# Graph layer: edge and node MLPs, degree-scaled sums, RMS and layer normalisation

A Trainium2 kernel in raw Bass, and a series of changes to it. Each change is traced through the code, then its result is given.

The edge phase handles 98 batches of four 128-edge tiles. Pool gathers rows of `x` into the 40-slot ring `xs`, tensor runs the edge MLP and the degree counts in PSUM banks, vector forms messages and running sums, and scalar scales these sums and stores them in `sums_d`. Pool reloads the sums in blocks of 16 tiles, scatters them into `agg_d`, and adds the partial sums left at the end of each of the seven groups with `join`. The node phase runs over blocks of 2048 rows in steps of four tiles: a node MLP on `x` plus the sums, RMS scaling, a residual and layer normalisation into `on`, which sync and scalar store. Each engine runs its own stream, and explicit semaphores with computed counts order everything, with `Count` standing for a batch or step number inside a hardware loop.

## The inputs

The reference program's inputs, by name, type and shape:

~~~text
x: float32 [100000, 128]
src: int32 [50000]
dst: int32 [50000]
edge_attr_64: float32 [50000, 64]
L0_gnn_W1n: float32 [128, 128]
L0_gnn_b1n: float32 [128]
L0_gnn_W2n: float32 [128, 128]
L0_gnn_b2n: float32 [128]
L0_gnn_W1e: float32 [64, 128]
L0_gnn_b1e: float32 [128]
L0_gnn_W2e: float32 [128, 128]
L0_gnn_b2e: float32 [128]
L0_gnn_gin_eps: float32 []
L0_gnn_rms_w: float32 [128]
~~~

## The kernel

This version passes the check below. Parts that the changes do not touch are left out, as marked.

~~~python
import concourse.bass as bass
from concourse import mybir
from contextlib import ExitStack
class Count:
    def __init__(self, i, per, base):
        self.i, self.per, self.base = i, per, base
    def __add__(self, k):
        return Count(self.i, self.per, self.base + k)
    def __sub__(self, k):
        return Count(self.i, self.per, self.base - k)
    def __mul__(self, k):
        return Count(self.i, self.per * k, self.base * k)
    def __floordiv__(self, k):
        assert self.per % k == 0
        return Count(self.i, self.per // k, self.base // k)
    def value(self):
        return self.i * self.per + self.base
def build(nc, x, src, dst, edge_attr, W1n, b1n, W2n, b2n, W1e, b1e, W2e, b2e, gin_eps, rms_w, out):
    f32 = mybir.dt.float32
    bf16 = mybir.dt.bfloat16
    f16 = mybir.dt.float16
    i32 = mybir.dt.int32
    ALU = mybir.AluOpType
    ACT = mybir.ActivationFunctionType
    AXIS = mybir.AxisListType
    P = 128
    N, D = x.shape
    E, ED = edge_attr.shape
    RMS_EPS = 1.1920929e-07
    EPS_FLOOR = 1e-12
    LN_EPS = 1e-05
    TB = 4
    W = TB * P
    G, GB = 7, 14
    GT = GB * TB
    BATCHES = G * GB
    T = BATCHES * TB
    PAD = T * P - E
    PAD_P, PAD_K = PAD // GT, PAD % GT
    assert 0 < PAD < GT * P and PAD_K > 0 and PAD_P + 1 <= 16
    NO_NODE = 2 * N
    XS, XF = 40, 8
    SR = 4
    EB, ER = 2, 4
    LB = 4
    DR = 4
    TEMPS = 8
    SKIP = 1000000.0
    BIG = 65536.0
    RB = 4 * TB
    RELOADS = -(-T // RB)
    PAIR, JOIN_LAG = 2, 10
    JOINS = [(q + 1) * PAIR * GB + JOIN_LAG for q in range((G - 1) // PAIR)]
    assert (G - 1) % PAIR == 0 and JOINS[-1] < BATCHES - 1
    HIGH = -(-N // P)
    assert HIGH % 2 == 0
    PICK = HIGH // 2
    DIGIT = 2048
    assert E < 65504 and (N + P) * 2 < 2 ** 24
    BN = 16
    ROWS = P * BN
    SPB = BN // TB
    BLOCKS = -(-N // ROWS)
    STEPS = SPB * BLOCKS
    STARTS = [max(N - ROWS * (i + 1), 0) for i in range(BLOCKS)]
    LAST_P = STARTS[-2] // BN
    assert STARTS[-2] % BN == 0 and 96 < LAST_P < P
    XR, AR = 4, 4
    RR, ZR = 4, 16
    OUT_LAG = 6
    OR = 4
    SPLIT = BLOCKS - 4
    LONE, ROUND = 34, SPB * XR
    BOTH = LONE + 4 * ROUND
    SA, SF = BOTH - 7, BOTH - 18
    agg_d = nc.dram_tensor("agg_scratch", (N + P, D), f32)
    agg_rows = agg_d[:, :]
    low_d = nc.dram_tensor("src_low_scratch", (T * P,), f16)
    ends_d = nc.dram_tensor("ends_scratch", (3 * G * P,), f32)
    sums_d = nc.dram_tensor("sums_scratch", (BATCHES * P, TB * D), f32)
    with ExitStack() as ctx:
        def sb(name, shape, dt=f32):
            return ctx.enter_context(nc.sbuf_tensor(name, shape, dt))
        def sem(name):
            return ctx.enter_context(nc.semaphore(name))
        def sems(name, n):
            return [sem(f"{name}{i}") for i in range(n)]
        ident = sb("ident", [P, P])
# ... lines 89 to 112 left out
        starts_f = sb("starts_f", [1, BLOCKS])
        waits_f = sb("waits_f", [1, BLOCKS])
        waits_i = sb("waits_i", [1, BLOCKS], i32)
        counting = ctx.enter_context(ExitStack())
        def sb(name, shape, dt=f32):
            return counting.enter_context(nc.sbuf_tensor(name, shape, dt))
# ... lines 119 to 124 left out
        def sb(name, shape, dt=f32):
            return ctx.enter_context(nc.sbuf_tensor(name, shape, dt))
# ... lines 127 to 131 left out
        def sb(name, shape, dt=f32):
            return early.enter_context(nc.sbuf_tensor(name, shape, dt))
# ... lines 134 to 171 left out
        def groups(a):
            return a.rearrange("p (r k) -> p r k", r=G)
# ... lines 174 to 176 left out
        def sb(name, shape, dt=f32):
            return digits.enter_context(nc.sbuf_tensor(name, shape, dt))
# ... lines 179 to 184 left out
        def sb(name, shape, dt=f32):
            return setting.enter_context(nc.sbuf_tensor(name, shape, dt))
# ... lines 187 to 189 left out
        def sb(name, shape, dt=f32):
            return early.enter_context(nc.sbuf_tensor(name, shape, dt))
# ... lines 192 to 198 left out
        def sb(name, shape, dt=f32):
            return persistent.enter_context(nc.sbuf_tensor(name, shape, dt))
# ... lines 201 to 222 left out
        ps = [ctx.enter_context(nc.psum_tensor(f"bank{i}", [P, 512], f32)) for i in range(8)]
# ... lines 224 to 279 left out
        weighed = sem("weighed")
        summed = sem("summed")
        scaled_ready = sem("scaled_ready")
        stored = sems("stored", SR)
        reloaded = sems("reloaded", 2)
        scattered = sems("scattered", 2)
        tails_in = sems("tails_in", len(JOINS))
        fin_summed = sem("fin_summed")
        fin_scaled = sem("fin_scaled")
        fin_added = sem("fin_added")
        xn_in = sems("xn_in", XR)
        ag_in = sems("ag_in", AR)
        out_sent = sems("out_sent", OR)
        cT_done = sem("cT_done")
# ... lines 294 to 319 left out
        def at(n):
            return n.value() if isinstance(n, Count) else n
        def need(eng, s, value):
            assert not isinstance(value, Count) or value.base > 0
            if not (isinstance(value, int) and value <= 0):
                eng.wait_ge(s, at(value))
        def run(eng, first, rounds, unroll, step):
            with eng.Fori(0, rounds) as i:
                for u in range(first, first + unroll):
                    step(Count(i, unroll, u), u)
            return first + rounds * unroll
        def apart(eng, passed):
            eng.sem_inc(passed, 1)
        def live(n, total):
            return not isinstance(n, int) or 0 <= n < total
        def column(a, t):
            return a[:, bass.ds(at(t), 1)]
        CONSTS = 9
        ZERO_FIRST, ZERO_MORE, ZERO_THEN = 8, 14, 20
        ZERO_AHEAD = len(agg_zeroed)
        ZERO_BLOCKS = N // ROWS
        ZERO_DMAS = ZERO_BLOCKS + 2
        ZERO_REST = (N + P - ZERO_BLOCKS * ROWS) // BN
        assert (N + P - ZERO_BLOCKS * ROWS) % BN == 0 and 112 < ZERO_REST < P
        SRC_REST, DST_LOADS, WEIGHTS = G - 2 + 3, G - 2 + 6, 8
        COUNTS = (0, 1, 6, 7)
        FIN_LAG = 6
        def of_edge(r, p=0, k=0):
            return (G - 1 - r) * GT * P - PAD + p * GT + k
        def runs_of(edges, at_edge, rows, n):
            return bass.AP(edges.tensor, at_edge, [[GT, rows], [1, n]])
        def stores(s, batches):
            return 16 * len(range(s, batches, SR))
        def scatters(q):
            return sum(t % GT < GT - 1 for k in range(q % 2, q, 2) for t in range(k * RB, min((k + 1) * RB, T)))
        def in_group_order(a, i):
            return a[STARTS[i]:STARTS[i] + ROWS, :].rearrange("(p c) d -> p c d", p=P)
        def late(B):
            return isinstance(B, int) and B >= BLOCKS - 2
        def scaled_steps(n, u, lag, near):
            if not isinstance(n, int) or n < STEPS + 4:
                return [(n - lag, u - lag)] if live(n - lag, STEPS) else []
            def reached(i):
                return min(STEPS + 4 - lag + 2 * (i - STEPS - 4), i - near)
            return [(m, m) for m in range(reached(n), min(reached(n + 1), STEPS))]
        def act_tiles(m, w):
            B = m // SPB
            return (2, 3) if w < SF or isinstance(B, int) and (SPLIT <= B < BLOCKS - 2 or B == BLOCKS - 1) else (3,)
        def main_tiles(m, w):
            B = m // SPB
            return (0, 1) if w < SF or isinstance(B, int) and B >= SPLIT else (0, 1, 2)
        def late_tiles(B):
            return (2,) if B == BLOCKS - 2 else (0, 1)
        MAIN = STEPS - SPB
        def place(m, u):
            B, w = m // SPB, u // SPB
            return B, w % XR, (w + 1) % AR, u % SPB * TB
        def store_step(eng, k):
            B, o, c = BLOCKS - 1, (BLOCKS - 1) % OR, k * TB
            eng.wait_ge(on_late, SPB + k + 1)
            eng.wait_ge(on_act, B * SPB + k + 1)
            rows = out[0:STARTS[-2], :].rearrange("(p c) d -> p c d", c=BN)
            eng.dma_start(rows[0:96, c:c + TB, :], on[0:96, o, c:c + TB, :]).then_inc(out_sent[o], 16)
            eng.dma_start(rows[96:LAST_P, c:c + TB, :], on[96:LAST_P, o, c:c + TB, :]).then_inc(out_sent[o], 16)
        @block.sync
        def _(sp):
# ... lines 386 to 396 left out
            def zero(first, last):
                for k in range(first, min(last, ZERO_BLOCKS)):
                    need(sp, agg_zeroed[k % ZERO_AHEAD], 16 * (k // ZERO_AHEAD))
                    sp.dma_start(agg_d[k * ROWS:(k + 1) * ROWS, :].rearrange("(p c) d -> p c d", p=P),
                                 zeros[:, :, :]).then_inc(agg_zeroed[k % ZERO_AHEAD], 16)
            zero(0, 2)
            for o, i in ((w1e[:, :], W1e), (w2e[:, :], W2e), (w1n[:, :], W1n), (w2n[:, :], W2n),
# ... lines 404 to 420 left out
            def row_loads(q):
                n = min(LB, BATCHES - q * LB) * W
                need(sp, picks_ready, (q - 1) * LB)
                sp.dma_start(lowq[:, q % 2, 0:n],
                             low_d[q * LB * W:q * LB * W + n].rearrange("(o c) -> o c", o=1).partition_broadcast(P)
                             ).then_inc(lowq_in[q % 2], 16)
            def edge_loads(c):
                s, r, k, n = c % ER, c * EB // GB, c * EB * TB % GT, EB * TB * ED
                def rows(lo, hi, skip):
                    sp.dma_start(ea[lo:hi, s, skip:, :].rearrange("p t d -> p (t d)"),
                                 bass.AP(edge_attr.tensor, of_edge(r, lo, k + skip) * ED,
                                         [[GT * ED, hi - lo], [1, n - skip * ED]])).then_inc(ea_in[s], 16)
                need(sp, eaT_done, (c - ER + 1) * EB)
                if r < G - 1:
                    rows(0, P, 0)
                else:
                    assert PAD_K == EB * TB
                    rows(PAD_P + (k == 0), P, 0)
# ... lines 439 to 443 left out
            zero(ZERO_THEN, ZERO_BLOCKS)
            rest = agg_d[ZERO_BLOCKS * ROWS:N + P, :]
            sp.dma_start(rest[0:112 * BN, :].rearrange("(p c) d -> p c d", p=112), zeros[0:112, :, :]
                         ).then_inc(agg_zeroed[ZERO_BLOCKS % ZERO_AHEAD], 16)
            sp.dma_start(rest[112 * BN:ZERO_REST * BN, :], zeros[0:(ZERO_REST - 112) * BN, 0, :]
                         ).then_inc(agg_zeroed[(ZERO_BLOCKS + 1) % ZERO_AHEAD], 16)
            def tail_loads(q):
                for s in range(SR):
                    sp.wait_ge(stored[s], stores(s, (q + 1) * PAIR * GB))
                sp.dma_start(tails[:, q * PAIR:(q + 1) * PAIR, :],
                             bass.AP(sums_d, (((q * PAIR + 1) * GB - 1) * P * TB + TB - 1) * D,
                                     [[TB * D, P], [GB * P * TB * D, PAIR], [1, D]])).then_inc(tails_in[q], 16)
            for c in range(4, BATCHES // EB):
                edge_loads(c)
                if c % 2 == 0 and c // 2 * LB < BATCHES:
                    row_loads(c // 2)
                if c * EB + EB in JOINS:
                    tail_loads(JOINS.index(c * EB + EB))
            def load_x(i):
                need(sp, z_ready, (i - XR + 1) * SPB)
                sp.dma_start(xn[:, i % XR, :, :], in_group_order(x, i)).then_inc(xn_in[i % XR], 16)
            def load_sums(i):
                joins = sp.value_load(waits_i[0:1, i:i + 1], min_val=16, max_val=16 * G)
                need(sp, cT_done, (i - AR + 1) * SPB)
                sp.wait_ge(fin_added, joins)
                sp.dma_start(ag[:, (i + 1) % AR, :, :], in_group_order(agg_d, i)).then_inc(ag_in[(i + 1) % AR], 16)
            sp.wait_ge(waits_ready, 1)
            sp.wait_ge(msg_ready, XS + XS)
            for k in range(ZERO_AHEAD):
                sp.wait_ge(agg_zeroed[k], 16 * len(range(k, ZERO_DMAS, ZERO_AHEAD)))
            for i in range(XR):
                load_x(i)
# ... lines 476 to 478 left out
            for i in range(BLOCKS + OUT_LAG):
# ... lines 480 to 487 left out
                elif C >= 0:
                    sp.wait_ge(on_main, (C + 1) * SPB)
                    sp.wait_ge(on_act, (C + 1) * SPB)
                    if late(C):
                        sp.wait_ge(on_late, SPB)
                    sp.dma_start(in_group_order(out, C), on[:, o, :, :]).then_inc(out_sent[o], 16)
            for o in range(OR):
                blocks = len(range(o, BLOCKS, OR))
                sp.wait_ge(out_sent[o], 16 * (blocks + (2 * SPB - 1) * int((BLOCKS - 1) % OR == o)))
        @block.gpsimd
        def _(pool):
# ... lines 499 to 509 left out
            COUNT_LEAD, MIX_LEAD = 16, 3
            def gather(b):
                if b == XS - TEMPS:
                    pool.wait_ge(lists_ready, 1)
                if b < XS - TEMPS:
                    need(pool, counted, min(BATCHES, b * TB - COUNT_LEAD))
                elif b < XS:
                    need(pool, m_done, b - (XS - TEMPS) - MIX_LEAD)
                else:
                    pool.wait_ge(msg_ready, b - XS + 1)
                if b * TB == GT:
                    pool.wait_ge(src_rest, 16 * SRC_REST)
                need(pool, xs_in[b % XF], b // XF * 16 * TB)
                for j in range(TB):
                    t = b * TB + j
                    pool.indirect_dma_start(out=xs[:, b % XS, j, :], out_offset=None, in_=x,
                                            in_offset=bass.IndirectOffsetOnAxis(ap=src_x[:, t:t + 1], axis=0)
                                            ).then_inc(xs_in[b % XF], 16)
            def refill(q):
                batches = min((q + 1) * RB, T) // TB
                for s in range(SR):
                    pool.wait_ge(stored[s], stores(s, batches))
                need(pool, scattered[q % 2], 16 * scatters(q))
                n = batches - q * RB // TB
                pool.dma_start(reload[:, q % 2, 0:n * TB, :].rearrange("p (b j) d -> p b (j d)", j=TB),
                               bass.AP(sums_d, q * P * RB * D, [[TB * D, P], [P * TB * D, n], [1, TB * D]])
                               ).then_inc(reloaded[q % 2], 16)
            def scatter(t):
                q, c = t // RB, t % RB
                if c == 0:
                    pool.wait_ge(reloaded[q % 2], 16 * (q // 2 + 1))
                if t % GT < GT - 1:
                    pool.indirect_dma_start(out=agg_rows,
                                            out_offset=bass.IndirectOffsetOnAxis(ap=sca_i[:, t:t + 1], axis=0),
                                            in_=reload[:, q % 2, c, :], in_offset=None,
                                            bounds_check=N - 1, oob_is_err=False).then_inc(scattered[q % 2], 16)
                if c == RB // 2 and q + 1 < RELOADS:
                    refill(q + 1)
            def last_block(r):
                return ((r + 1) * GT - 1) // RB
            def join(r):
                for k in (last_block(r), last_block(r) - 1):
                    pool.wait_ge(scattered[k % 2], 16 * scatters(k + 2))
                pool.wait_ge(fin_scaled, r + 1)
                need(pool, fin_added, 16 * r)
                pool.indirect_dma_start(out=agg_rows, out_offset=bass.IndirectOffsetOnAxis(ap=fin_i[:, r:r + 1], axis=0),
                                        in_=joined[:, r, :], in_offset=None, bounds_check=N + P - 1,
                                        oob_is_err=True, compute_op=ALU.add).then_inc(fin_added, 16)
            def scatter_and_join(t):
                scatter(t)
                for r in range(G - 1):
                    if t == (last_block(r) + 1) * RB + 3:
                        join(r)
            for b in range(4):
                gather(b)
            pool.iota(low_i[:, :], pattern=[[P, 2]], base=0, channel_multiplier=1).then_inc(consts, 1)
            pool.iota(fin_no_i[:, :], pattern=[[1, 1]], base=N, channel_multiplier=1).then_inc(consts, 1)
            pool.iota(starts_i[:, :], pattern=[[-ROWS, BLOCKS]], base=N - ROWS, channel_multiplier=0).then_inc(consts, 1)
            pool.memset(ones_b[:, :], 1.0).then_inc(consts, 1)
            pool.memset(step_m[:, :], 0.0).then_inc(step_set, 1)
# ... lines 570 to 573 left out
            for k, (fill, base) in enumerate(((0.5, 0), (-0.5, 1), (0.5, 1 - P))):
                pool.wait_ge(step_set, 3 + k)
                pool.affine_select(out=step_m[:, :], in_=step_m[:, :], compare_op=ALU.not_equal, fill=fill, base=base,
                                   pattern=[[-1, P]], channel_multiplier=1).then_inc(step_set, 1)
            for b in range(4, XS):
                gather(b)
            for b in range(XS, BATCHES):
                gather(b)
            for k in range(ZERO_AHEAD):
                pool.wait_ge(agg_zeroed[k], 16 * len(range(k, ZERO_DMAS, ZERO_AHEAD)))
            refill(0)
            for t in range(T):
                scatter_and_join(t)
            join(G - 1)
            def node_step(n, u):
                m, w = n - 6, u - 6
                if live(m, STEPS):
                    _, xsl, _, h = place(m, w)
                    pool.wait_ge(rms_ready, at(m + 1))
                    pool.wait_ge(z_ready, at(m - 1))
                    apart(pool, pool_passed)
                    for j in range(TB):
                        last = pool.tensor_scalar(xsc[:, w % 2, j, :], xn[:, xsl, h + j, :], rms[:, w % 4, j:j + 1], 1.0,
                                                  ALU.mult, ALU.mult)
                    last.then_inc(xsc_ready, 1)
                for m, w in scaled_steps(n, u, 18, 15):
                    if not SF <= w < MAIN:
                        continue
                    v, B, o, h = w % ZR, m // SPB, w // SPB % OR, w % SPB * TB
                    if h == 0:
                        pool.wait_ge(mean_ready, at(B + 1))
                        pool.wait_ge(rstd_ready, at(B + 1))
                        pool.wait_ge(out_sent[o], at(B // OR * 16))
                        apart(pool, pool_passed)
                    for j in main_tiles(m, w):
                        last = pool.tensor_scalar(on[:, o, h + j, :], z[:, v, j, :],
                                                  neg_mean[:, v // SPB, h + j:h + j + 1],
                                                  rstd[:, v // SPB, h + j:h + j + 1], ALU.add, ALU.mult)
                    last.then_inc(on_main, 1)
            node_step(BOTH - 1, BOTH - 1)
            pool.wait_ge(mean_ready, SF // SPB + 1)
            pool.wait_ge(rstd_ready, SF // SPB + 1)
            pool.wait_ge(on_main, SF)
            for n in range(run(pool, BOTH, 6, ROUND, node_step), STEPS + 15):
                node_step(n, n)
        @block.scalar
        def _(act):
            for r in range(1, G - 1):
                act.dma_start(dst_x[:, r, :], runs_of(dst, of_edge(r) - 1, P, GT + 2)).then_inc(dst_in, 16)
            act.wait_ge(dst_padded, 1)
# ... lines 624 to 652 left out
            def take_inputs(b, u):
                act.wait_ge(eaT_done, at(b + 1))
                need(act, h_done, b - 1)
                act.activation(eaT[:, u % 2, :], ps[2][0:ED, :], ACT.Copy).then_inc(eaT_ready, 1)
            def join_scale(r, bank, k):
                act.activation(joined[:, r, :], bank[:, k * D:(k + 1) * D], ACT.Copy, scale=fin_dd[:, r:r + 1]
                               ).then_inc(fin_scaled, 1)
            def edge_step(b, u):
                if live(b, BATCHES):
                    act.wait_ge(h_done, at(b + 1))
                    need(act, m_done, b - 1)
                    act.activation(he[:, u % 2, :], ps[3][:, :], ACT.Relu, bias=b1e_c[:, 0:1]).then_inc(h_ready, 1)
                m, s = b - 6, (u - 6) % SR
                if live(m, BATCHES):
                    act.wait_ge(scaled_ready, at(m + 1))
                    act.dma_start(sums_d[:, :].rearrange("(b p) c -> b p c", p=P)[bass.ds(at(m), 1), :, :].rearrange(
                        "b p c -> p (b c)"), scaled[:, s, :, :].rearrange("p j d -> p (j d)")).then_inc(stored[s], 16)
                m, s = b - 3, (u - 3) % 2
                if live(m, BATCHES):
                    act.wait_ge(msg_ready, at(m + 1))
                    act.wait_ge(ds_ready, at(m + 1))
                    need(act, summed, (m - 1) * TB)
                    for j in range(TB):
                        last = act.activation(weights[:, s, j, :], msg[:, s, j, :], ACT.Copy, scale=ds[:, s, j:j + 1])
                    last.then_inc(weighed, 1)
                if live(b + 1, BATCHES):
                    take_inputs(b + 1, u + 1)
                m, w = b - 2, u - 2
                if live(m, BATCHES):
                    act.wait_ge(deg_ready, at(m + 1))
                    act.activation(ds[:, w % 2, :], deg[:, w % DR, :], ACT.Sqrt).then_inc(ds_ready, 1)
                m, w = b - 5, u - 5
                if live(m, BATCHES):
                    need(act, stored[w % SR], m // SR * 16)
                    act.wait_ge(summed, at((m + 1) * TB))
                    for j in range(TB):
                        last = act.activation(scaled[:, w % SR, j, :], sums[:, w % 2, j, :], ACT.Copy,
                                              scale=column(dd, m * TB + j))
                    last.then_inc(scaled_ready, 1)
            act.wait_ge(dd_scaled, 1)
            act.wait_ge(wts_in, 16 * WEIGHTS)
            take_inputs(0, 0)
            for b in range(BATCHES + 6):
                edge_step(b, b)
                if b in JOINS:
                    q = JOINS.index(b)
                    act.wait_ge(fin_summed, PAIR * (q + 1))
                    for k in range(PAIR):
                        join_scale(q * PAIR + k, ps[3], k)
            act.wait_ge(fin_summed, G)
            join_scale(G - 1, ps[7], 0)
            def root_variance(k, c):
                act.wait_ge(variance_ready, at(k + 1))
                need(act, rstd_ready, k - 1)
                act.activation(spread[:, c % 2, :], variance[:, c % 2, :], ACT.Sqrt, bias=ln_eps[:, 0:1],
                               scale=1.0 / D).then_inc(spread_ready, 1)
            def node_step(n, u):
                m, s = n - 6, (u - 6) % 4
                if live(m, STEPS):
                    act.wait_ge(ssq_ready, at(m + 1))
                    need(act, z_ready, m - 3)
                    act.activation(rms[:, s, :], ssq[:, (u - 6) // SPB % 4, s * TB:s * TB + TB], ACT.Sqrt,
                                   bias=rms_eps[:, 0:1], scale=1.0 / D).then_inc(rms_ready, 1)
                m, s = n - 2, (u - 2) % 2
                if live(m, STEPS):
                    act.wait_ge(cT_done, at(m + 1))
                    need(act, hn_done, m - 1)
                    act.activation(cT[:, s, :], ps[s][:, :], ACT.Copy).then_inc(cT_ready, 1)
                m, s = n - 3, (u - 3) % 2
                if live(m, STEPS):
                    act.wait_ge(hn_done, at(m + 1))
                    need(act, o_done, m - 1)
                    act.activation(hn[:, s, :], ps[2 + s][:, :], ACT.Relu, bias=b1n_c[:, 0:1]).then_inc(hn_ready, 1)
                k, c = (n - 16) // SPB, (u - 16) // SPB
                if u % SPB == 0 and live(k, BLOCKS) and not late(k):
                    root_variance(k, c)
                k, c = (n - 14) // SPB, (u - 14) // SPB
                if u % SPB == 2 and late(k) and k < BLOCKS:
                    root_variance(k, c)
                m, w = n - 5, u - 5
                if live(m, STEPS):
                    s = w % 4
                    act.wait_ge(res_ready, at(m + 1))
                    if s == 0:
                        need(act, variance_ready, m // SPB - 3)
                    for j in range(TB):
                        last = act.activation(squares[:, s % 2, j, :], res[:, s, j, :], ACT.Square,
                                              accum_out=ssq[:, w // SPB % 4, s * TB + j:s * TB + j + 1])
                    last.then_inc(ssq_ready, 1)
                for m, w in scaled_steps(n, u, 20, 16):
                    v, B, o, h = w % ZR, m // SPB, w // SPB % OR, w % SPB * TB
                    act.wait_ge(offset_ready, at(B + 1))
                    if h == 0:
                        need(act, out_sent[o], B // OR * 16)
                    for j in act_tiles(m, w):
                        last = act.activation(on[:, o, h + j, :], z[:, v, j, :], ACT.Identity,
                                              bias=offset[:, v // SPB, h + j:h + j + 1],
                                              scale=rstd[:, v // SPB, h + j:h + j + 1])
                    last.then_inc(on_act, 1)
            for n in range(36):
                node_step(n, n)
            run(act, 36, 4, ROUND, node_step)
            assert 36 + 4 * ROUND == SF + 20
            for n in range(run(act, SF + 20, 6, ROUND, node_step), STEPS + 16):
                node_step(n, n)
            for k in range(SPB // 2, SPB):
                store_step(act, k)
        @block.vector
        def _(dve):
            done = [0]
            def link(ins):
                done[0] += 1
                ins.then_inc(dchain, 1)
                dve.wait_ge(dchain, done[0])
            def g3(a):
                return groups(a[:, :])
# ... lines 769 to 777 left out
            dve.tensor_copy(g3(dst_hi), hi_i[:, :, :])
            dve.tensor_scalar(g3(dst_step), lo_i[:, :, :], -1.0, 0.5, ALU.mult, ALU.add).then_inc(dst_cols, 1)
            dve.wait_ge(src_first, 16)
            dve.wait_ge(src_rest, 16 * SRC_REST)
# ... lines 782 to 798 left out
            dve.tensor_copy(ends[:, 1, :], groups(start)[:, :, GT - 1])
            dve.tensor_reduce(ends[:, 2, :], groups(left), AXIS.X, ALU.max).then_inc(ends_ready, 1)
            link(dve.scalar_tensor_tensor(groups(sca_f), groups(eqn), SKIP, here, ALU.mult, ALU.add))
            dve.tensor_copy(sca_i[:, :], sca_f)
# ... lines 803 to 895 left out
            for g in range(G):
                link(dve.scalar_tensor_tensor(waits_f[:, :], starts_f[:, :], last_f[:, g:g + 1], waits_f[:, :],
                                              ALU.is_le, ALU.add))
            link(dve.tensor_scalar(waits_f[:, :], waits_f[:, :], 1.0, 16.0, ALU.max, ALU.mult))
            dve.tensor_copy(waits_i[:, :], waits_f[:, :]).then_inc(waits_ready, 1)
            dve.wait_ge(src_cols, 2)
# ... lines 902 to 910 left out
            def floor_degrees(b, u):
                dve.wait_ge(deg_picked, at(b + 1))
                dve.tensor_scalar(deg[:, u % DR, :], deg[:, u % DR, :], 1.0, None, ALU.max).then_inc(deg_floored, 1)
            def invert_degrees(b, u):
                dve.wait_ge(deg_floored, at(b + 1))
                dve.reciprocal(deg[:, u % DR, :], deg[:, u % DR, :]).then_inc(deg_ready, 1)
            def sum_tile(b, u, j):
                if j == 0:
                    dve.wait_ge(weighed, at(b + 1))
                    need(dve, scaled_ready, b - 1)
                need(dve, summed, b * TB + j)
                dve.scalar_tensor_tensor(sums[:, u % 2, j, :], sums[:, (u - (j == 0)) % 2, (j - 1) % TB, :],
                                         column(cont, b * TB + j), weights[:, u % 2, j, :], ALU.mult, ALU.add
                                         ).then_inc(summed, 1)
            def messages(b, u, slot):
                dve.wait_ge(xs_in[u % XF], at((b // XF + 1) * (16 * TB)))
                dve.wait_ge(m_done, at(b + 1))
                need(dve, weighed, b - 1)
                dve.tensor_tensor(msg[:, u % 2, :, :].rearrange("p j d -> p (j d)"), ps[4 + u % 2][:, :],
                                  xs[:, slot, :, :].rearrange("p j d -> p (j d)"), ALU.add
                                  ).then_inc(msg_ready, 1)
            def edge_step(b, u, slot):
                picking, found, mixed, adding = live(b + 1, BATCHES), live(b - 1, BATCHES), live(b - 2, BATCHES), u >= 4
                if picking:
                    dve.wait_ge(lowq_in[(u + 1) // LB % 2], at(((b + 1) // (2 * LB) + 1) * 16))
                    need(dve, second_counted, b)
                for c in range(3 + TB):
                    if picking and c < 2:
                        picked_column = pick_column(u + 1, c)
                        if c == 1:
                            picked_column.then_inc(picks_ready, 1)
                    if found:
                        if c == 0:
                            degree(b - 1, u - 1, 2)
                        if c == 1:
                            degree(b - 1, u - 1, 3).then_inc(deg_picked, 1)
                        if c == 2:
                            floor_degrees(b - 1, u - 1)
                        if c == 3:
                            invert_degrees(b - 1, u - 1)
                    if live(b, BATCHES):
                        if c == 4:
                            degree(b, u, 0)
                        if c == 5:
                            degree(b, u, 1).then_inc(first_picked, 1)
                    if adding and 2 <= c < 2 + TB:
                        sum_tile(b - 4, u - 4, c - 2)
                    if mixed and c == 2 + TB:
                        messages(b - 2, u - 2, slot)
            for b in range(BATCHES + 4):
                edge_step(b, b, (b - 2) % XS)
            dve.tensor_copy(ps[6][:, :].rearrange("p (j d) -> p j d", d=D),
                            rms_b[:, :].unsqueeze(1).to_broadcast([P, TB, D])).then_inc(w_set, 1)
            dve.wait_ge(w_set, 1)
            def invert_spread(k, c):
                dve.wait_ge(spread_ready, at(k + 1))
# ... lines 967 to 984 left out
            def set_variance(k, c):
                dve.wait_ge(total_ready, at(k + 1))
                need(dve, spread_ready, k - 1)
                dve.scalar_tensor_tensor(variance[:, c % 2, :], ssq[:, c % 4, :], LN_EPS, total[:, c % 2, :],
                                         ALU.mult, ALU.add).then_inc(variance_ready, 1)
            def chain(n, u, lag, phase, of_late, operation):
                k = (n - lag) // SPB
                if u % SPB == phase and live(k, BLOCKS) and late(k) == of_late:
                    operation(k, (u - lag) // SPB)
            def finish(m, w, tiles, finished):
                v, B, o, h = w % ZR, m // SPB, w // SPB % OR, w % SPB * TB
                if h == 0:
                    dve.wait_ge(rstd_ready, at(B + 1))
                    dve.wait_ge(mean_ready, at(B + 1))
                    need(dve, out_sent[o], B // OR * 16)
                for j in tiles:
                    last = dve.tensor_scalar(on[:, o, h + j, :], z[:, v, j, :], neg_mean[:, v // SPB, h + j:h + j + 1],
                                             rstd[:, v // SPB, h + j:h + j + 1], ALU.add, ALU.mult)
                last.then_inc(finished, 1)
            def node_step(n, u):
                both = u >= BOTH
                m, s = n - 4, (u - 4) % RR
                if live(m, STEPS):
# ... lines 1008 to 1010 left out
                    dve.tensor_tensor(res[:, s, :, :].rearrange("p j d -> p (j d)"), ps[4 + s % 2][:, :],
                                      xn[:, xsl, h:h + TB, :].rearrange("p j d -> p (j d)"),
                                      ALU.add).then_inc(res_ready, 1)
                chain(n, u, 13, 1, True, set_variance)
                chain(n, u, 15, 3, True, set_offset)
# ... lines 1016 to 1051 left out
                if live(m, STEPS):
# ... lines 1053 to 1055 left out
                    if both:
                        need(dve, on_main, m - ZR + 1)
                        dve.wait_ge(xsc_ready, at(m - SA + 1))
                        dve.tensor_tensor(z[:, v, :, :].rearrange("p j d -> p (j d)"), ps[7][:, :],
                                          xsc[:, w % 2, :, :].rearrange("p j d -> p (j d)"), ALU.add).then_inc(z_ready, 1)
                    else:
                        dve.wait_ge(rms_ready, at(m + 1))
                        for j in range(TB):
                            last = dve.scalar_tensor_tensor(z[:, v, j, :], xn[:, xsl, h + j, :], rms[:, s, j:j + 1],
                                                            xsc[:, w % 2, j, :], ALU.mult, ALU.add)
                        last.then_inc(z_ready, 1)
                chain(n, u, 12, 0, True, sum_parts)
                if live(n - 18, STEPS) and not both:
                    finish(n - 18, u - 18, main_tiles(n - 18, u - 18), on_main)
                m = n - 16
                if isinstance(n, int) and (BLOCKS - 2) * SPB <= m < STEPS:
                    finish(m, m, late_tiles(m // SPB), on_late)
            for n in range(LONE):
                node_step(n, n)
            run(dve, LONE, (BOTH - LONE) // ROUND, ROUND, node_step)
            for n in range(run(dve, BOTH, 6, ROUND, node_step), STEPS + 16):
                node_step(n, n)
        @block.tensor
        def _(pe):
            pe.wait_ge(ident_s, 1)
            pe.wait_ge(src_cols, 1)
            for j in range(TB):
# ... lines 1083 to 1109 left out
            def pick_counts(b, u, half):
                pe.wait_ge(picks_ready, at(b + 1))
                need(pe, deg_picked if half else first_picked, b)
                for j in range(TB // 2):
                    tile = half * TB // 2 + j
                    for c in range(2):
                        for d in range(2):
                            last = pe.matmul(ps[COUNTS[tile]][:, 0:PICK], picks[:, u % 2, c, tile * P:(tile + 1) * P],
                                             table[:, c, d, :], start=c == 0 and d == 0, stop=c == 1 and d == 1)
                last.then_inc(second_counted if half else first_counted, 1)
            def turn_inputs(b, u):
                c = u // EB
                pe.wait_ge(ea_in[c % ER], at((b // (EB * ER) + 1) * 16))
                apart(pe, pe_passed)
                for j in range(TB):
                    last = pe.transpose(ps[2][0:ED, j * P:(j + 1) * P], ea[:, c % ER, u % EB * TB + j, :], ident[:, :])
                last.then_inc(eaT_done, 1)
            def join_tails(r, bank, k, of):
                pe.matmul(bank[:, k * D:(k + 1) * D], same[:, r, :], of, start=True, stop=True).then_inc(fin_summed, 1)
            def edge_step(b, u):
                s, r = u % 2, (u - 1) % 2
                if live(b, BATCHES):
                    pe.wait_ge(eaT_ready, at(b + 1))
                    need(pe, h_ready, b)
                    if b - 1 in JOINS:
                        pe.wait_ge(fin_scaled, PAIR * (JOINS.index(b - 1) + 1))
                    pe.matmul(ps[3][:, :], w1e[:, :], eaT[:, s, :], start=True, stop=True).then_inc(h_done, 1)
                if live(b + 1, BATCHES):
                    turn_inputs(b + 1, u + 1)
                if live(b, BATCHES):
                    pick_counts(b, u, 0)
                if u >= 1:
                    need(pe, msg_ready, b - 2)
                    pe.matmul(ps[4 + r][:, :], ones_b[:, :], bias[:, 0, :, :].rearrange("p j d -> p (j d)"),
                              start=True, stop=False)
                    pe.wait_ge(h_ready, at(b))
                    for j in range(TB):
                        last = pe.matmul(ps[4 + r][:, j * P:(j + 1) * P], he[:, r, j * P:(j + 1) * P], w2e[:, :],
                                         start=False, stop=j == TB - 1)
                    last.then_inc(m_done, 1)
                if b in JOINS:
                    q = JOINS.index(b)
                    pe.wait_ge(tails_in[q], 16)
                    pe.wait_ge(h_ready, b + 1)
                    for k in range(PAIR):
                        join_tails(q * PAIR + k, ps[3], k, tails[:, q * PAIR + k, :])
                if live(b, BATCHES):
                    pick_counts(b, u, 1)
            pe.wait_ge(lists_ready, 1)
            turn_inputs(0, 0)
            pe.wait_ge(table_ready, 1)
            for b in range(BATCHES + 1):
                edge_step(b, b)
            pe.wait_ge(summed, T)
            join_tails(G - 1, ps[7], 0, sums[:, (BATCHES - 1) % 2, TB - 1, :])
            def node_step(n, u):
                m, s = n - 4, (u - 4) % 2
                if live(m, STEPS):
                    need(pe, res_ready, m - 1)
                    pe.matmul(ps[4 + s][:, :], ones_b[:, :], bias[:, 1, :, :].rearrange("p j d -> p (j d)"),
                              start=True, stop=False)
                    pe.wait_ge(hn_ready, at(m + 1))
                    for j in range(TB):
                        last = pe.matmul(ps[4 + s][:, j * P:(j + 1) * P], hn[:, s, j * P:(j + 1) * P], w2n[:, :],
                                         start=False, stop=j == TB - 1)
                    last.then_inc(o_done, 1)
                m, s = n - 1, (u - 1) % 2
                if live(m, STEPS):
                    B, xsl, asl, h = place(m, u - 1)
                    pe.wait_ge(xn_in[xsl], at((B // XR + 1) * 16))
                    need(pe, cT_ready, m - 1)
                    for j in range(TB):
                        pe.matmul(ps[s][:, j * P:(j + 1) * P], xn[:, xsl, h + j, :], ident[:, :], is_transpose=True,
                                  start=j == 0, stop=False)
                    pe.wait_ge(ag_in[asl], at((B // AR + 1) * 16))
                    for j in range(TB):
                        last = pe.matmul(ps[s][:, j * P:(j + 1) * P], ag[:, asl, h + j, :], ident[:, :],
                                         is_transpose=True, start=False, stop=j == TB - 1)
                    last.then_inc(cT_done, 1)
                m, s = n - 2, (u - 2) % 2
                if live(m, STEPS):
                    if isinstance(m, int) and m < 2:
                        pe.wait_ge(fin_scaled, G)
                    pe.wait_ge(cT_ready, at(m + 1))
                    need(pe, hn_ready, m - 1)
                    pe.matmul(ps[2 + s][:, :], w1n[:, :], cT[:, s, :], start=True, stop=True).then_inc(hn_done, 1)
# ... lines 1196 to 1199 left out
_INS = ['x', 'src', 'dst', 'edge_attr_64', 'L0_gnn_W1n', 'L0_gnn_b1n', 'L0_gnn_W2n', 'L0_gnn_b2n', 'L0_gnn_W1e',
        'L0_gnn_b1e', 'L0_gnn_W2e', 'L0_gnn_b2e', 'L0_gnn_gin_eps', 'L0_gnn_rms_w']
def kernel(**inputs):
# ... lines 1203 to 1208 left out
    for name in _INS:
# ... lines 1210 to 1212 left out
        args.append(nc.dram_tensor(f"in_{name}", a.shape, _mybir.dt.from_np(a.dtype), kind="ExternalInput").ap())
    out = nc.dram_tensor("out_0", arrays["in_x"].shape, _mybir.dt.float32, kind="ExternalOutput").ap()
# ... lines 1215 to 1218 left out
~~~

## The check

Each version is built for the chip and then run in the instruction-level simulator with its race detector on. The run must end, and the outputs must be finite and agree with the reference within bounds. A version can fail by a data race (a PSUM bank conflict among them), a semaphore race, a deadlock, NaN or inf, wrong values, a read of memory that it has not written, or a refusal by the build. The simulator fills memory that was never written with NaN and refuses most reads of bytes that still belong to an earlier tile.

## Change 1, to the kernel above

~~~diff
--- before.py
+++ after.py
@@ -577,13 +577,22 @@
                                    pattern=[[-1, P]], channel_multiplier=1).then_inc(step_set, 1)
             for b in range(4, XS):
                 gather(b)
+            BEFORE, BESIDE = 10, 135
             for b in range(XS, BATCHES):
                 gather(b)
-            for k in range(ZERO_AHEAD):
-                pool.wait_ge(agg_zeroed[k], 16 * len(range(k, ZERO_DMAS, ZERO_AHEAD)))
-            refill(0)
-            for t in range(T):
-                scatter_and_join(t)
+                if b == XS:
+                    for k in range(ZERO_AHEAD):
+                        pool.wait_ge(agg_zeroed[k], 16 * len(range(k, ZERO_DMAS, ZERO_AHEAD)))
+                done, parts = max(b - XS - BEFORE, 0), BATCHES - XS - BEFORE
+                if b == XS + BEFORE:
+                    refill(0)
+                for t in range(done * BESIDE // parts, (done + 1) * BESIDE // parts if b >= XS + BEFORE else 0):
+                    scatter(t)
+            for t in range(BESIDE, T):
+                scatter(t)
+                for r in range(G - 1):
+                    if t == max(BESIDE + 12 + r, (last_block(r) + 1) * RB + 3):
+                        join(r)
             join(G - 1)
             def node_step(n, u):
                 m, w = n - 6, u - 6
~~~

The change makes Pool issue the first `BESIDE` scatters, with `refill(0)` and the `agg_zeroed` waits, between its later gathers, and delays some joins to later tiles. Two things are to be checked: whether every `stored` count that an interleaved `refill` awaits can be reached from gathers already issued, and whether `join(r)`, at its new tile, runs only after all of group r's `scattered` writes have landed.

`refill(q)` awaits `stores(s, batches)` with `batches` equal to 4(q + 1), so batches through 4q + 3 must be stored. Scalar stores batch m in `edge_step(m + 6)`, and its previous step waits on `msg_ready` for batch m + 2, so gathers through 4q + 5 suffice. `refill(0)` runs after gather 50. The last interleaved one, `refill(8)`, is called at t = 120 with b = 93 and needs gather 37. All the needed gathers precede the first refill. The `agg_zeroed` counts come from sync's zero stores, issued ahead of `edge_loads(4)`.

`last_block(r)` is 3, 6, 10, 13, 17, 20 for r = 0 to 5, and the joins run at tiles 147, 148, 179, 227, 291, 339. For r = 0 and 1, `refill(8)` and `refill(9)` already awaited even blocks through 6 and odd ones through 7. For the others the tile is the fourth of block `last_block(r) + 1`. Block `last_block(r)` is wholly issued, none of `last_block(r) + 2` is, and `refill(last_block(r) + 1)` awaited the other parity. Each count therefore means whole, landed blocks.

Verdict: it passes the check.

Result: the version passed the check.

## Change 2, on top of change 1

~~~diff
--- before.py
+++ after.py
@@ -49,9 +49,7 @@
     BIG = 65536.0
     RB = 4 * TB
     RELOADS = -(-T // RB)
-    PAIR, JOIN_LAG = 2, 10
-    JOINS = [(q + 1) * PAIR * GB + JOIN_LAG for q in range((G - 1) // PAIR)]
-    assert (G - 1) % PAIR == 0 and JOINS[-1] < BATCHES - 1
+    EARLY = 4
     HIGH = -(-N // P)
     assert HIGH % 2 == 0
     PICK = HIGH // 2
@@ -283,7 +281,7 @@
         stored = sems("stored", SR)
         reloaded = sems("reloaded", 2)
         scattered = sems("scattered", 2)
-        tails_in = sems("tails_in", len(JOINS))
+        tails_in = sem("tails_in")
         fin_summed = sem("fin_summed")
         fin_scaled = sem("fin_scaled")
         fin_added = sem("fin_added")
@@ -447,18 +445,14 @@
                          ).then_inc(agg_zeroed[ZERO_BLOCKS % ZERO_AHEAD], 16)
             sp.dma_start(rest[112 * BN:ZERO_REST * BN, :], zeros[0:(ZERO_REST - 112) * BN, 0, :]
                          ).then_inc(agg_zeroed[(ZERO_BLOCKS + 1) % ZERO_AHEAD], 16)
-            def tail_loads(q):
-                for s in range(SR):
-                    sp.wait_ge(stored[s], stores(s, (q + 1) * PAIR * GB))
-                sp.dma_start(tails[:, q * PAIR:(q + 1) * PAIR, :],
-                             bass.AP(sums_d, (((q * PAIR + 1) * GB - 1) * P * TB + TB - 1) * D,
-                                     [[TB * D, P], [GB * P * TB * D, PAIR], [1, D]])).then_inc(tails_in[q], 16)
             for c in range(4, BATCHES // EB):
                 edge_loads(c)
                 if c % 2 == 0 and c // 2 * LB < BATCHES:
                     row_loads(c // 2)
-                if c * EB + EB in JOINS:
-                    tail_loads(JOINS.index(c * EB + EB))
+            for s in range(SR):
+                sp.wait_ge(stored[s], stores(s, (G - 1) * GB))
+            sp.dma_start(tails[:, :, :], bass.AP(sums_d, ((GB - 1) * P * TB + TB - 1) * D,
+                                                 [[TB * D, P], [GB * P * TB * D, G - 1], [1, D]])).then_inc(tails_in, 16)
             def load_x(i):
                 need(sp, z_ready, (i - XR + 1) * SPB)
                 sp.dma_start(xn[:, i % XR, :, :], in_group_order(x, i)).then_inc(xn_in[i % XR], 16)
@@ -555,11 +549,6 @@
                 pool.indirect_dma_start(out=agg_rows, out_offset=bass.IndirectOffsetOnAxis(ap=fin_i[:, r:r + 1], axis=0),
                                         in_=joined[:, r, :], in_offset=None, bounds_check=N + P - 1,
                                         oob_is_err=True, compute_op=ALU.add).then_inc(fin_added, 16)
-            def scatter_and_join(t):
-                scatter(t)
-                for r in range(G - 1):
-                    if t == (last_block(r) + 1) * RB + 3:
-                        join(r)
             for b in range(4):
                 gather(b)
             pool.iota(low_i[:, :], pattern=[[P, 2]], base=0, channel_multiplier=1).then_inc(consts, 1)
@@ -701,13 +690,18 @@
             act.wait_ge(dd_scaled, 1)
             act.wait_ge(wts_in, 16 * WEIGHTS)
             take_inputs(0, 0)
-            for b in range(BATCHES + 6):
+            for b in range(9):
                 edge_step(b, b)
-                if b in JOINS:
-                    q = JOINS.index(b)
-                    act.wait_ge(fin_summed, PAIR * (q + 1))
-                    for k in range(PAIR):
-                        join_scale(q * PAIR + k, ps[3], k)
+            for b in range(run(act, 9, 11, 8, edge_step), BATCHES + 6):
+                edge_step(b, b)
+                if b == BATCHES:
+                    act.wait_ge(fin_summed, EARLY)
+                    for r in range(EARLY):
+                        join_scale(r, ps[2], r)
+                if b == BATCHES + 2:
+                    act.wait_ge(fin_summed, G - 1)
+                    for r in range(EARLY, G - 1):
+                        join_scale(r, ps[3], r - EARLY)
             act.wait_ge(fin_summed, G)
             join_scale(G - 1, ps[7], 0)
             def root_variance(k, c):
@@ -936,7 +930,7 @@
                 dve.wait_ge(m_done, at(b + 1))
                 need(dve, weighed, b - 1)
                 dve.tensor_tensor(msg[:, u % 2, :, :].rearrange("p j d -> p (j d)"), ps[4 + u % 2][:, :],
-                                  xs[:, slot, :, :].rearrange("p j d -> p (j d)"), ALU.add
+                                  xs[:, bass.ds(slot, 1), :, :].rearrange("p s j d -> p (s j d)"), ALU.add
                                   ).then_inc(msg_ready, 1)
             def edge_step(b, u, slot):
                 picking, found, mixed, adding = live(b + 1, BATCHES), live(b - 1, BATCHES), live(b - 2, BATCHES), u >= 4
@@ -1140,8 +1134,6 @@
                 if live(b, BATCHES):
                     pe.wait_ge(eaT_ready, at(b + 1))
                     need(pe, h_ready, b)
-                    if b - 1 in JOINS:
-                        pe.wait_ge(fin_scaled, PAIR * (JOINS.index(b - 1) + 1))
                     pe.matmul(ps[3][:, :], w1e[:, :], eaT[:, s, :], start=True, stop=True).then_inc(h_done, 1)
                 if live(b + 1, BATCHES):
                     turn_inputs(b + 1, u + 1)
@@ -1156,19 +1148,21 @@
                         last = pe.matmul(ps[4 + r][:, j * P:(j + 1) * P], he[:, r, j * P:(j + 1) * P], w2e[:, :],
                                          start=False, stop=j == TB - 1)
                     last.then_inc(m_done, 1)
-                if b in JOINS:
-                    q = JOINS.index(b)
-                    pe.wait_ge(tails_in[q], 16)
-                    pe.wait_ge(h_ready, b + 1)
-                    for k in range(PAIR):
-                        join_tails(q * PAIR + k, ps[3], k, tails[:, q * PAIR + k, :])
                 if live(b, BATCHES):
                     pick_counts(b, u, 1)
             pe.wait_ge(lists_ready, 1)
             turn_inputs(0, 0)
             pe.wait_ge(table_ready, 1)
-            for b in range(BATCHES + 1):
+            for b in range(8):
                 edge_step(b, b)
+            for b in range(run(pe, 8, 11, 8, edge_step), BATCHES + 1):
+                edge_step(b, b)
+                if b == BATCHES - 1:
+                    pe.wait_ge(tails_in, 16)
+                    for r in range(EARLY):
+                        join_tails(r, ps[2], r, tails[:, r, :])
+            for r in range(EARLY, G - 1):
+                join_tails(r, ps[3], r - EARLY, tails[:, r, :])
             pe.wait_ge(summed, T)
             join_tails(G - 1, ps[7], 0, sums[:, (BATCHES - 1) % 2, TB - 1, :])
             def node_step(n, u):
~~~

The change rolls most of the scalar and tensor engines' edge steps into loops, loads `tails` in one DMA, and moves the early groups' joins to the end of the edge phase. Two things are to be checked: whether each looped `edge_step` keeps the slots and wait counts of its batch, and whether `ps[2]` and `ps[3]` have had their last edge-phase read before `join_tails` writes them.

Scalar's loop, `run(act, 9, 11, 8, edge_step)`, covers batches 9 to 96, and tensor's covers 8 to 95. A trip advances eight batches, a multiple of 2, `SR`, `DR` and `EB * ER`, so slots taken from `u` repeat exactly. A division such as `m // SR` gives 2i + (u - 5) // 4, the batch's own quotient. `live` accepts every `Count`, but b + 1 peaks at 97 and b - 6 starts at 3, so all are real batches.

The last `take_inputs` reads `ps[2]` and raises `eaT_ready` to 98. Tensor awaits 98 in `edge_step(97, 97)`, before joins 0 to 3 write there. The last `he` activation reads `ps[3]` and raises `h_ready` to 98, awaited in `edge_step(98, 98)` before joins 4 and 5. `tails_in` needs 84 stored batches, the last issued in scalar's step 89, so scalar's waits on `fin_summed` after steps 98 and 100 close no circle. The first node matmuls into both banks wait for `fin_scaled` at G.

Verdict: it passes the check.

Result: the version passed the check.

## Change 3, on top of change 2

~~~diff
--- before.py
+++ after.py
@@ -539,11 +539,11 @@
                                             bounds_check=N - 1, oob_is_err=False).then_inc(scattered[q % 2], 16)
                 if c == RB // 2 and q + 1 < RELOADS:
                     refill(q + 1)
-            def last_block(r):
-                return ((r + 1) * GT - 1) // RB
             def join(r):
-                for k in (last_block(r), last_block(r) - 1):
-                    pool.wait_ge(scattered[k % 2], 16 * scatters(k + 2))
+                q = ((r + 1) * GT - 1) // RB
+                for k in (q, q - 1):
+                    n = sum(t % GT < GT - 1 for t in range(k * RB, min((k + 1) * RB, (r + 1) * GT)))
+                    pool.wait_ge(scattered[k % 2], 16 * (scatters(k) + n))
                 pool.wait_ge(fin_scaled, r + 1)
                 need(pool, fin_added, 16 * r)
                 pool.indirect_dma_start(out=agg_rows, out_offset=bass.IndirectOffsetOnAxis(ap=fin_i[:, r:r + 1], axis=0),
@@ -580,7 +580,7 @@
             for t in range(BESIDE, T):
                 scatter(t)
                 for r in range(G - 1):
-                    if t == max(BESIDE + 12 + r, (last_block(r) + 1) * RB + 3):
+                    if t == max(BESIDE + 12 + r, (r + 1) * GT + 4):
                         join(r)
             join(G - 1)
             def node_step(n, u):
@@ -960,7 +960,14 @@
                         sum_tile(b - 4, u - 4, c - 2)
                     if mixed and c == 2 + TB:
                         messages(b - 2, u - 2, slot)
-            for b in range(BATCHES + 4):
+            for b in range(10):
+                edge_step(b, b, (b - 2) % XS)
+            with dve.Fori(0, 11) as i:
+                slot = nc.s_assert_within((i + 1) * XF - ((i + 1) * 13 >> 6) * XS, 0, XS - XF,
+                                          skip_runtime_bounds_check_because="13 * k >> 6 is k // 5 for k up to 11")
+                for u in range(10, 10 + XF):
+                    edge_step(Count(i, XF, u), u, slot + (u - 10))
+            for b in range(10 + 11 * XF, BATCHES + 4):
                 edge_step(b, b, (b - 2) % XS)
             dve.tensor_copy(ps[6][:, :].rearrange("p (j d) -> p j d", d=D),
                             rms_b[:, :].unsqueeze(1).to_broadcast([P, TB, D])).then_inc(w_set, 1)
~~~

The change has `join` end its counts at group r's last scatter, runs joins 2 and 4 seven tiles earlier and joins 3 and 5 one tile later, and rolls most of the vector engine's edge steps into a loop. Two things are to be checked: whether the looped `edge_step` uses the right `xs` slot and guards for each batch, and whether the `scattered` counts in `join(r)` can be reached only once all of group r's writes have landed.

The loop covers b = 10 to 97 with `u` from 10 to 17. `messages` handles batch 8(i + 1) + (u - 10), and `13 * k >> 6` equals k // 5 for k = 1 to 11, so `slot + (u - 10)` is that batch modulo 40. Eight divides evenly into `XF` and `2 * LB`, so the `xs_in` and `lowq_in` counts follow. `live` also lets b + 1 = 98 through; its `lowq_in` count of 208 is the one batch 97 awaited, and tensor never reads that pick. This place holds.

`join(2)` runs at t = 172 with q = 10. Blocks 0, 2, 4, 6 and 8 hold 79 scatters, and n is 7 for tiles 160 to 166, so it awaits 16 × 86 on `scattered[0]`. `refill(10)` established only 16 × 79. By t = 172 twelve scatters of block 10 are issued, including 168 to 172 of the next group, with no wait on `scattered[0]` between. The Trainium skill, "DMA: Bandwidth & Descriptors", says that increments of DMAs sharing a semaphore mix as each engine finishes. Later tiles can fill the count while a group 2 write is outstanding, so the wait is ambiguous.

Verdict: it fails with a semaphore race.

Result: the version failed with a semaphore race.

~~~text
SemaphoreRace: Pool (I-3161) waits for semaphore $177 scattered0 >= 1376, which can be met by Pool (I-3119) (incremented it to 1280), Pool (I-3122) (incremented it to 1296), Pool (I-3125) (incremented it to 1312), Pool (I-3128) (incremented it to 1328), Pool (I-3131) (incremented it to 1344), Pool (I-3134) (incremented it to 1360), Pool (I-3137) (incremented it to 1376) and also by Pool (I-3134) (incremented it to 1360), Pool (I-3137) (incremented it to 1376), Pool (I-3140) (incremented it to 1392), Pool (I-3149) (incremented it to 1408), Pool (I-3152) (incremented it to 1424), Pool (I-3155) (incremented it to 1440), Pool (I-3158) (incremented it to 1456): on hardware the wait may pass after either.
~~~

## Change 4, to the kernel above

~~~diff
--- before.py
+++ after.py
@@ -1131,8 +1131,6 @@
                 if live(b, BATCHES):
                     pe.wait_ge(eaT_ready, at(b + 1))
                     need(pe, h_ready, b)
-                    if b - 1 in JOINS:
-                        pe.wait_ge(fin_scaled, PAIR * (JOINS.index(b - 1) + 1))
                     pe.matmul(ps[3][:, :], w1e[:, :], eaT[:, s, :], start=True, stop=True).then_inc(h_done, 1)
                 if live(b + 1, BATCHES):
                     turn_inputs(b + 1, u + 1)
~~~

The change removes the tensor engine's wait on `fin_scaled` ahead of the `ps[3]` matmul in the batch after each join. Two things are to be checked: whether `join_tails` writes `ps[3]` only after the activation into `he` has read it, and whether the remaining waits on `eaT_ready` and `h_ready` place both `join_scale` reads of `ps[3]` before the next matmul there.

At b = 38, the first entry of `JOINS`, scalar's `he` activation reads `ps[3]` and raises `h_ready` to 39. Tensor's `pe.wait_ge(h_ready, b + 1)` awaits 39 before the two `join_tails` matmuls write columns of `ps[3]`, so the first place holds.

Scalar's `edge_step(38, 38)` also calls `take_inputs(39, 39)`, which raises `eaT_ready` to 40. Only after that step does scalar await `fin_summed` at 2 and run two `join_scale` reads of `ps[3]`. Tensor, after `join_tails` and `pick_counts(b, u, 1)`, enters `edge_step(39, 39)`. It awaits `eaT_ready` at 40 and `h_ready` at 39, both raised before the reads. `pick_counts` waits only on `picks_ready` and `deg_picked`, which vector raises.

Nothing holds the 512-column `w1e` matmul into `ps[3]` behind `join_scale`. It can overwrite the joined tails, and the Trainium skill, "PSUM — Partial Sum Buffer", says that two engines on one bank and quadrant at once raise a collision and corrupt reads. The read and the write race.

Verdict: it fails with a data race.

Result: the version failed with a data race.

~~~text
PsumBankConflict: PSUM bank conflict (core 0): Activation READ(bank3) and the earlier PE WRITE(bank3) both use PSUM bank 3, partitions 0-31, and nothing orders them: the earlier instruction is PE instruction #1807 and engine Activation is only synchronized with PE instructions through #1798. Two engines may not access one 2048-byte PSUM bank within the same 32-partition quadrant at the same time, reads included and whether or not their bytes overlap (here partitions 0-127 on PE and 0-127 on Activation): the bank is one single-ported RAM per partition and the hardware does not arbitrate. On trn2 the NEFF runs to completion and NRT reports TRAINIUM_NC_ERROR_TYPE_PSUM_COLLISION (NRT_EXEC_COMPLETED_WITH_ERR, code 1004), a colliding read can return corrupted data and a colliding Activation or DVE write is mostly dropped; measured for every pairing of a PE write, an Activation read or write and a DVE read or write in one block, clean across quadrants and across banks. Order the two with a semaphore wait, or put them on different banks. (neuron-cc's scheduler fences such pairs, in a pass concourse does not run; Tile serializes the accesses to each PSUM bank.)
[cut]
~~~
